# A change to a kernel

A Trainium2 kernel in raw Bass. Each change is traced through the code before it is run; then its result is given, and at the end why.

## The inputs

From the reference program:

~~~python
kernel_name = 'mk_xattn_ffn_d1_seqx_r4_6fd75a'
~~~

The reference program's inputs, by name, type and shape:

~~~text
x: float32 [1, 2048, 256]
ctx_1024: float32 [1, 1601, 256]
mask_BxS2_bk0: bool [1, 1601]
L0_xattn_ln_x_g: float32 [256]
L0_xattn_ln_x_b: float32 [256]
L0_xattn_ln_l_g: float32 [256]
L0_xattn_ln_l_b: float32 [256]
L0_xattn_q_gamma: float32 [64]
L0_xattn_k_gamma: float32 [64]
L0_xattn_W_q: float32 [256, 256]
L0_xattn_W_kv: float32 [256, 512]
L0_xattn_W_out: float32 [256, 256]
L0_xattn_b_out: float32 [256]
L0_ffn_w1: float32 [1024, 256]
L0_ffn_conv_w: float32 [1024, 1, 3]
L0_ffn_conv_b: float32 [1024]
L0_ffn_w2: float32 [256, 1024]
~~~

## The kernel

This version passes the check below. Parts that the changes do not touch are left out, as marked.

~~~python
from contextlib import ExitStack
import numpy as np
import concourse.bass as bass
from concourse import mybir
ALU = mybir.AluOpType
ACT = mybir.ActivationFunctionType
AX = mybir.AxisListType
F32 = mybir.dt.float32
F16 = mybir.dt.float16
BF16 = mybir.dt.bfloat16
I32 = mybir.dt.int32
U8 = mybir.dt.uint8
P = 128
# ... lines 14 to 26 left out
    def __init__(self, engine, sem, before=0, passed=None):
        self.engine, self.sem, self.before, self.n, self.passed = engine, sem, before, 0, passed
# ... lines 29 to 39 left out
):
    S, D = x.shape[1], x.shape[2]
    S2 = ctx_in.shape[1]
    DH = q_gamma.shape[0]
    INNER = w_q.shape[1]
    H = INNER // DH
    HID = w1.shape[0]
    T = S // P
# ... lines 48 to 53 left out
    NT = 2 * (XP + CP)
    QUAD = 4
    HP = H // 2
    OW = DH + 1
    CHUNK = 4 * P
    NCH = S // CHUNK
    SUB = CHUNK // P
    VW = 2 * DH + 1
# ... lines 62 to 72 left out
    with es:
        def sb(name, shape, dt):
            return es.enter_context(nc.sbuf_tensor(name, shape, dt))
        def sem(name):
            return es.enter_context(nc.semaphore(name))
        sc = [es.enter_context(nc.psum_tensor(f"sc{i}", [P, 2, 512], F32)) for i in range(2)]
        heads = es.enter_context(nc.psum_tensor("heads", [P, 2, 512], F32))
        bx = es.enter_context(nc.psum_tensor("bx", [P, 512], F32))
        by = es.enter_context(nc.psum_tensor("by", [P, 512], F32))
        bank = [sc[0][:, 0, :], sc[0][:, 1, :], sc[1][:, 0, :], sc[1][:, 1, :], heads[:, 0, :], heads[:, 1, :], bx[:, :], by[:, :]]
        xs = sb("xs", [P, NT, D], F32)
        att = xs[:, T:NT, :]
# ... lines 85 to 109 left out
        grow = sb("grow", [P, 2 * DH], F32)
# ... lines 111 to 118 left out
        rec = sb("rec", [P, 2, SUB], F32)
# ... lines 120 to 137 left out
        at[0] = 3 * QUAD * CHUNK
# ... lines 139 to 142 left out
        prob = view(QUAD * 2 * CHUNK).rearrange("p (k e c) -> p k e c", k=QUAD, e=2)
        rest = view(QUAD * CHUNK).bitcast(BF16).rearrange("p (k e c) -> p k e c", k=QUAD, e=2)
# ... lines 145 to 169 left out
        uq = [qf[:, 2 * HID + n * HID // 2:2 * HID + (n + 1) * HID // 2].bitcast(F16) for n in range(2)]
        ores = [cbuf[:, (2 + n) * BT * D:(3 + n) * BT * D].rearrange("p (t d) -> p t d", t=BT) for n in range(2)]
        probh = arena[:, 0:QUAD * 2 * CHUNK].bitcast(BF16).rearrange("p (k e c two) -> p k e c two", k=QUAD, e=2, two=2)[:, :, :, :, 1]
        names = """ln_in ln_ps ln_ready w_norm w_rest w_values w_proj mask_in row_zero w_ffn pairs_in ident_ready consts zero_ready count_step
            count_ready scale_ready limit_ready max_ps max_step max_taken qst_ready kq_ready shift_col shift_ps
            shift_ready kb_ready col_in stats_step rstd_step rstd_ready z_ready zt_ready
# ... lines 176 to 182 stand in the diff
        d_x = [sem(f"x_in{i}") for i in range(XP)]
        d_c = [sem(f"c_in{i}") for i in range(CFULL + 1)]
        scores_ready = [sem(f"scores_ready{j}") for j in range(QUAD)]
        exp_done = [sem(f"exp_done{j}") for j in range(QUAD)]
        rest_ready = [sem(f"rest_ready{j}") for j in range(QUAD)]
# ... lines 188 to 202 left out
        ut = [b[:, :, :].rearrange("p b c -> p (b c)") for b in (sc[0], heads, sc[1])]
        uqt = [t[:, 0:512].bitcast(F16) for t in ut]
        ob = [bank[7][:, 0:D], bank[6][:, 0:D]]
        def edge_bank(n):
            b = bank[7][:, D:D + 2 * J] if n == 0 else bank[5][:, 0:2 * J]
            return b.rearrange("p (j e) -> p j e", e=2)
# ... lines 209 to 214 stand in the diff
            return (n * FT + t) % 2 if n < NF - 1 else (2, 0, 1, 2)[t]
        by_dve = [(NF - 2) * FT + 3, (NF - 1) * FT + 2]
        def taken(m):
            if m in by_dve:
                return s[f"uq_late{by_dve.index(m)}"], 1
# ... lines 220 to 228 left out
        def wait(engine, name, value):
            if not isinstance(value, int) or value > 0:
                engine.wait_ge(s[name] if isinstance(name, str) else name, value)
# ... lines 232 to 237 left out
        def first_projections(engine, turn, finish, last=None):
# ... lines 239 to 267 left out
        def _(sp):
# ... lines 269 to 298 left out
            def stage_keys(g, n, i, first=False):
                for pr in range(2):
# ... lines 301 to 303 left out
                    sp.dma_start(kst[:, pr, :, :, :], kk[:, g, bass.ds(i * QUAD + 2 * pr, 2), :, :]).then_inc(k_staged[pr], 16)
# ... lines 305 to 359 left out
        def _(pool):
# ... lines 361 to 375 left out
            def norm_scale(n, kind):
# ... lines 377 to 379 left out
                if kind == "latent":
                    g.tensor_scalar(rs[:, 0, :], mv[:, :, 1], 1.0 + LN_EPS, LN_EPS * LN_EPS, ALU.mult, ALU.add).then_inc(s["rstd_step"], 1)
                else:
                    g.tensor_scalar(rs[:, 0, :], mv[:, :, 1], LN_EPS, None, ALU.add).then_inc(s["rstd_step"], 1)
# ... lines 384 to 391 left out
            def bias_to_rows(n):
                row = b_out.rearrange("(a t d) -> a t d", a=1, t=1)
                pool.wait_ge(s["z_ready"], n + 1)
                pool.dma_start(xs[:, 2 * n:2 * n + 2, :], row.to_broadcast([P, 2, D]), accum_op=ALU.add).then_inc(s["bias_in"], 16)
# ... lines 396 to 404 left out
            def prep_scale(b, cols=slice(0, 2)):
                pool.wait_ge(s["prep_step"], 4 * b + 4)
# ... lines 407 to 410 left out
            def inverse_scale(m, t):
                pool.wait_ge(s["scale_step"], steps_before(m) + 1)
                g.tensor_scalar(fu[:, 1, t:t + 1], fu[:, 0, t:t + 1], QUANT_EPS, 1.0 / 127.0, ALU.max, ALU.mult).then_inc(s["scale_pool"], 1)
                pool.wait_ge(s["scale_pool"], m + 1)
                g.tensor_tensor(fu[:, 2, t:t + 1], fu[:, 1, t:t + 1], shifts[:, 3:4], ALU.pow).then_inc(s["uscale_ready"], 1)
            def scale_back(n, t):
# ... lines 417 to 422 left out
                g.tensor_tensor(fu[:, 3, t:t + 1], fu[:, 1, t:t + 1], wmean[:, 1:2], ALU.mult).then_inc(s["scale_back"], 1)
            def split_wout():
                pool.wait_ge(s["w_rest"], 48)
                pool.wait_ge(s["out_ready"], 1)
# ... lines 427 to 429 left out
                g.tensor_tensor(wout16[:, 1, :, :], wout[:, :, :], wout16[:, 0, :, :], ALU.subtract).then_inc(s["wout_ready"], 1)
# ... lines 431 to 441 left out
        def _(dve):
# ... lines 443 to 459 left out
            def key_bias():
                dve.wait_ge(s["col_in"], 16 * (CFULL + 1))
                e.tensor_scalar(kb[:, T:NT], mcol[:, :], -MASKED, MASKED + SHIFT, ALU.mult, ALU.add).then_inc(s["kb_ready"], 1)
            def gamma_product():
# ... lines 464 to 469 left out
                e.tensor_scalar(counti[64:65, 1:2], grow[64:65, DH:DH + 1], float(DH) ** 0.5, SAFE,
                                ALU.mult, ALU.is_gt).then_inc(s["limit_ready"], 1)
# ... lines 472 to 495 left out
            def squares(n, g0, par):
# ... lines 497 to 499 left out
                e.tensor_scalar(ss[:, par, 0, :].rearrange("p (t g) -> p t g", t=2)[:, :, g0:],
                                ss[:, par, 1, :].rearrange("p (t g) -> p t g", t=2)[:, :, g0:],
                                1.0 / DH, RMS_EPS * RMS_EPS, ALU.mult, ALU.max).then_inc(s["ss_ready"], 1)
            def v_low(n):
                wait(dve, "vhi_ready", n + 1)
                slots = bass.ds(2 * n, 2)
                e.tensor_tensor(v[:, slots, :, DH + 1:VW], pv, v[:, slots, :, 0:DH], ALU.subtract).then_inc(s["vlo_ready"], 1)
            def normed_heads(n, g0, par):
                wait(dve, "rms_ready", n + 1)
                wait(dve, "qkt_ready", n)
                for t in range(2):
                    r = ss[:, par, 2, t * 2 * H + g0:(t + 1) * 2 * H]
                    last = e.tensor_tensor(qkn[:, t, g0:, :], raw[par][:, t, g0:, :],
                                           r.rearrange("p (g a) -> p g a", a=1).to_broadcast([P, 2 * H - g0, DH]), ALU.mult)
                last.then_inc(s["qkn_ready"], 1)
            def k_low(n):
                wait(dve, "kh_ready", n + 1)
                slots = kk[:, :, bass.ds(2 * n, 2), :, :]
                e.tensor_tensor(slots[:, :, :, 1, :], pk.rearrange("p t g c -> p g t c"), slots[:, :, :, 0, :], ALU.subtract).then_inc(s["kl_ready"], 1)
            def q_low(n):
                wait(dve, "qh_ready", n + 1)
                cols = bass.ds(n * 2 * P, 2 * P)
                e.scalar_tensor_tensor(out=ql[:, :, cols], in0=pq.rearrange("p g t c -> p g (t c)"), scalar=gq[:, 3:4],
                                       in1=qh[:, :, cols], op0=ALU.mult, op1=ALU.subtract).then_inc(s["ql_ready"], 1)
# ... lines 524 to 560 left out
            def settle(value):
                if not isinstance(value, int):
                    dve.sem_inc(s["passed"], 1)
# ... lines 564 to 570 left out
            def remainder(n, j):
                dve.wait_ge(exp_done[j], n + 1)
                e.scalar_tensor_tensor(out=rest[:, j, :, :], in0=prob[:, j, :, :], scalar=SHRINK, in1=probh[:, j, :, :],
                                       op0=ALU.mult, op1=ALU.subtract).then_inc(rest_ready[j], 1)
# ... lines 575 to 578 left out
            def weights_mean():
                dve.wait_ge(s["wsum_ps"], 1)
                step = Chain(dve, s["wmean_step"], 0)
                step(e.tensor_reduce(wmean[:, 2:4], bx[:, 0:4].rearrange("p (w n) -> p w n", w=2), AX.X, ALU.add))
                step(e.tensor_scalar(wmean[:, 0:2], wmean[:, 2:4], 1.0 / (HID * D), QUANT_EPS, ALU.mult, ALU.max))
                e.reciprocal(wmean[:, 2:4], wmean[:, 0:2]).then_inc(s["wmean_ready"], 2)
                dve.wait_ge(s["w_rest"], 48)
                e.tensor_scalar(cw[:, :, :], cw[:, :, :], wmean[:, 0:1], None, ALU.mult)
# ... lines 587 to 609 stand in the diff
            def tile_of(b, t):
                return xs[:, bass.ds(b * 2 + t, 1), :].rearrange("p a d -> p (a d)")
            def add_attention(b):
                dve.wait_ge(s["y_ps"], b + 1)
                e.scalar_tensor_tensor(out=pair_of_tiles(b), in0=rows_bank(b)[1].rearrange("p (t d) -> p t d", t=2), scalar=1.0 / WOUT_SCALE, in1=pair_of_tiles(b),
                                       op0=ALU.mult, op1=ALU.add).then_inc(s["x1_ready"], 1)
            def heads_low(b):
                dve.wait_ge(s["ot_high"], b + 1)
                settle(b)
                e.tensor_tensor(ot16[:, 1, :], rows_bank(b)[0], ot16[:, 0, :], ALU.subtract).then_inc(s["ot_ready"], 1)
            def row_stats(b, c0=0):
                dve.wait_ge(s["x1_ready"], b + 1)
                settle(b)
                for t in range(2):
                    e.bn_stats(fst[:, c0 + t, :], tile_of(b, t)).then_inc(s["prep_step"], 1)
            def row_moments(b, c0=0):
                dve.wait_ge(s["prep_step"], 4 * b + 2)
                settle(b)
                for t in range(2):
                    e.bn_aggr(fmv[:, c0 + t, :], fst[:, c0 + t, :]).then_inc(s["prep_step"], 1)
            def row_normed(b):
                dve.wait_ge(s["rstd2_ready"], b + 1)
                settle(b)
                for t in range(2):
                    last = e.tensor_scalar(y[:, t, :], tile_of(b, t), fmv[:, t, 0:1], frs[:, 1, t:t + 1], ALU.subtract, ALU.mult)
# ... lines 635 to 638 left out
            def row_scale(b):
                dve.wait_ge(s["row_step"], 7 * b + 2)
                e.tensor_scalar(fq[:, 1, 0:2], fq[:, 0, 0:2], QUANT_EPS, 1.0 / 127.0, ALU.max, ALU.mult).then_inc(s["row_step"], 1)
            def row_inverse(b):
                dve.wait_ge(s["row_step"], 7 * b + 3)
                e.reciprocal(fq[:, 2, 0:2], fq[:, 1, 0:2]).then_inc(s["row_step"], 1)
            def row_rounded(b):
                dve.wait_ge(s["row_step"], 7 * b + 4)
                settle(b)
                for t in range(2):
                    last = e.tensor_scalar(y[:, t, :], y[:, t, :], fq[:, 2, t:t + 1], ROUND, ALU.mult, ALU.add)
                last.then_inc(s["row_step"], 1)
            def row_scaled_back(b):
                dve.wait_ge(s["row_step"], 7 * b + 5)
                settle(b)
                for t in range(2):
                    last = e.tensor_scalar(y[:, t, :], y[:, t, :], ROUND, fq[:, 1, t:t + 1], ALU.subtract, ALU.mult)
# ... lines 656 to 660 left out
            def row_low(b):
                dve.wait_ge(s["row_step"], 7 * b + 7)
                e.tensor_tensor(dq16[:, 1, :, :], y, dq16[:, 0, :, :], ALU.subtract).then_inc(s["dq_ready"], 1)
            def last_keys(nq, i):
                n = nq * 2 - 2 + i
                slots = kk[:, :, bass.ds(2 * n, 2), :, :]
                src = pk_late[i].rearrange("p t g c -> p g t c")
                dve.wait_ge(s["qkt_ready"], n + 1)
                settle(n)
                dve.wait_ge(s["kh_ready"], n + 1)
                settle(n)
                e.tensor_tensor(slots[:, :, :, 1, :], src, slots[:, :, :, 0, :], ALU.subtract).then_inc(s["kl_ready"], 1)
            def unit_with_rows(nq, b, c, hp):
                first = nq * (b + HP)
                first_quad(first, b + HP - 1, c + hp, 1 - hp)
                remainder(first + 1, 0)
                heads_low(b)
                for j in range(1, QUAD):
                    remainder(first + 1, j)
# ... lines 680 to 682 left out
                remainder(first + 2, 0)
                remainder(first + 2, 1)
                remainder(first + 2, 2)
                row_normed(b)
                remainder(first + 2, 3)
                row_largest(b)
                row_scale(b)
                remainder(first + 3, 0)
                row_inverse(b)
                remainder(first + 3, 1)
                row_rounded(b)
                remainder(first + 3, 2)
                row_scaled_back(b)
                remainder(first + 3, 3)
                row_high(b)
                remainder(first + 4, 0)
                row_low(b)
                for j in range(1, QUAD):
                    remainder(first + 4, j)
            def first_two_units(nq):
                over(3, nq, remainders)
                remainder(nq, 0)
# ... lines 705 to 710 stand in the diff
                remainders(nq + 1)
                for w in range(2):
                    remainder(nq + 2 + w, 0)
                    remainder(nq + 2 + w, 1)
                    weights_clipped(w)
# ... lines 716 to 720 left out
                dve.wait_ge(s["bias_in"], 16 * XP)
            def keys_and_first_quads(nq):
# ... lines 723 to 729 left out
                    for j in range(1, QUAD):
# ... lines 731 to 733 left out
                    for j in range(1, QUAD):
                        remainder(2, j)
            def left_tap(n, j):
                dve.wait_ge(s["center_ready"], n * J + j + 1)
                c = ct[n % 3][:, j, 1:FB]
                e.scalar_tensor_tensor(out=c, in0=hb[(n * J + j) % 3][:, 0:FB - 1], scalar=cw[:, j, 0:1], in1=c,
                                       op0=ALU.mult, op1=ALU.add).then_inc(s["left_ready"], 1)
            def right_tap(n, j):
                dve.wait_ge(s["left_ready"], n * J + j + 1)
                c = ct[n % 3][:, j, 0:FB - 1]
                e.scalar_tensor_tensor(out=c, in0=hb[(n * J + j) % 3][:, 1:FB], scalar=cw[:, j, 2:3], in1=c,
                                       op0=ALU.mult, op1=ALU.add).then_inc(s["taps_done"], 1)
            def edge_products(n):
                dve.wait_ge(s["edge_ps"], n + 1)
                e.tensor_tensor(edges[:, :, :], edge_bank(n), cw[:, :, 0:3:2], ALU.mult).then_inc(s["edge_step"], 1)
            def edge_taps(n, k):
# ... lines 750 to 753 left out
                e.tensor_tensor(c, c, edges[:, js, :], ALU.add).then_inc(s["edge_done"], 1)
            def largest(n, t):
# ... lines 756 to 761 left out
                e.tensor_scalar(fu[:, 1, t:t + 1], fu[:, 0, t:t + 1], QUANT_EPS, 1.0 / 127.0, ALU.max, ALU.mult).then_inc(s["scale_step"], 1)
                dve.wait_ge(s["scale_step"], steps_before(m) + 2)
                e.reciprocal(fu[:, 2, t:t + 1], fu[:, 1, t:t + 1]).then_inc(s["uscale_late"], 1)
            def result(n, t):
# ... lines 766 to 769 left out
                e.scalar_tensor_tensor(out=ores[m // BT % 2][:, m % BT, :], in0=product_bank(n, t), scalar=fu[:, 3, t:t + 1], in1=xs[:, m, :],
                                       op0=ALU.mult, op1=ALU.add).then_inc(s["res_ready"], 1)
            def whole(n, t):
# ... lines 773 to 775 left out
                e.tensor_scalar(uq[t % 2], uqt[turned(n, t)], -HALF_AT, None, ALU.add).then_inc(taken(m)[0], 1)
            def late_shift(i):
# ... lines 778 to 780 left out
                e.scalar_tensor_tensor(out=fq[:, 1, cols], in0=fmv[:, cols, 0], scalar=-1.0, in1=frs[:, 1, cols], op0=ALU.mult, op1=ALU.mult).then_inc(late_step[i], 1)
# ... lines 782 to 784 left out
            def late_scale(i):
                dve.wait_ge(late_step[i], 2)
                e.tensor_scalar(fq[:, 1, 2 * i:2 * i + 2], fq[:, 0, 2 * i:2 * i + 2], QUANT_EPS, 1.0 / 127.0, ALU.max, ALU.mult).then_inc(late_step[i], 1)
            def late_inverted(i):
                dve.wait_ge(late_step[i], 3)
                e.reciprocal(fq[:, 2, 2 * i:2 * i + 2], fq[:, 1, 2 * i:2 * i + 2]).then_inc(late_inverse[i], 1)
            def late_scaled_back(i):
                dve.wait_ge(late_rounded[i], 1)
                for t in range(2):
                    c = 2 * i + t
                    last = e.tensor_scalar(y_late[i][:, t, :], y_late[i][:, t, :], ROUND, fq[:, 1, c:c + 1], ALU.subtract, ALU.mult)
# ... lines 796 to 798 left out
                e.tensor_copy(dq_late[i][:, 0, :, :], y_late[i]).then_inc(late_step[i], 1)
            def late_low(i):
                dve.wait_ge(late_step[i], 5)
                e.tensor_tensor(dq_late[i][:, 1, :, :], y_late[i], dq_late[i][:, 0, :, :], ALU.subtract).then_inc(s["dq_ready"], 1)
            def feed_forward():
                left_tap(0, 0)
# ... lines 805 to 810 stand in the diff
                left_tap(0, 3)
                right_tap(0, 1)
                right_tap(0, 2)
                right_tap(0, 3)
                add_attention(NB - 2)
                edge_taps(0, 0)
# ... lines 817 to 898 left out
            with dve.Else():
# ... lines 900 to 903 left out
                with dve.Else():
# ... lines 905 to 911 left out
                    for hp in range(HP):
                        with dve.Fori(0, T) as t:
# ... lines 914 to 916 left out
                            for eh in range(2):
                                m = (t + hp * T) * 2 + eh
                                e.memset(largest_score[:, 0:1], -3e38).then_inc(s["max_step"], 1)
                                with dve.Fori(0, nq) as i:
# ... lines 921 to 926 left out
                                    e.tensor_copy(mqs[64:65, :], mrow[64:65, bass.ds(i * (QUAD * P), QUAD * P)]).then_inc(s["kq_ready"], 1)
# ... lines 928 to 933 left out
                                e.tensor_scalar(y[:, 0, 0:1], largest_score[:, 0:1], -1.0, MASKED,
                                                ALU.mult, ALU.max).then_inc(s["shift_col"], 1)
# ... lines 936 to 941 left out
                with dve.Fori(0, NCH - 1) as c:
                    for hp in range(HP):
                        b = c * HP + hp
                        first = nq * (b + HP)
# ... lines 946 to 973 left out
        def _(act):
            a_ = nc.scalar
# ... lines 976 to 981 left out
            with nc.allow_non_contiguous_dma(reason="a few hundred numbers, one per partition"):
                for i in range(2):
                    act.dma_start(gq[i * DH:(i + 1) * DH, 0:1], q_gamma.rearrange("(d a) -> d a", a=1)).then_inc(s["w_norm"], 16)
                    act.dma_start(gq[i * DH:(i + 1) * DH, 1:2], k_gamma.rearrange("(d a) -> d a", a=1)).then_inc(s["w_norm"], 16)
            act.dma_start(grow[64:65, 0:DH], q_gamma.rearrange("(a d) -> a d", a=1)).then_inc(s["w_norm"], 16)
            act.dma_start(grow[64:65, DH:2 * DH], k_gamma.rearrange("(a d) -> a d", a=1)).then_inc(s["w_norm"], 16)
            act.wait_ge(s["ln_ps"], 1)
            a_.activation(lng[:, :, :, :].rearrange("p i c k -> p (i c k)"), bank[2][:, 0:4 * KD], ACT.Copy).then_inc(s["ln_ready"], 1)
# ... lines 990 to 1003 left out
            def square(n, g0, par):
                wait(act, "raw_ready", n + 1)
                wait(act, "ss_ready", 2 * n)
                a_.activation(sq[:, :, g0:, :], raw[par][:, :, g0:, :], ACT.Square).then_inc(s["sq_ready"], 1)
            def k_high(n):
                wait(act, "qkt_ready", n + 1)
                a_.activation(kk[:, :, bass.ds(2 * n, 2), 0, :], pk.rearrange("p t g c -> p g t c"), ACT.Copy).then_inc(s["kh_ready"], 1)
            def v_high(n):
                wait(act, "v_ps", n + 1)
                a_.activation(v[:, bass.ds(2 * n, 2), :, 0:DH], pv, ACT.Copy).then_inc(s["vhi_ready"], 1)
            def q_high(n):
                cols = bass.ds(n * 2 * P, 2 * P)
                a_.activation(qh[:, :, cols], pq.rearrange("p g t c -> p g (t c)"),
                              ACT.Copy, scale=gq[:, 3:4]).then_inc(s["qh_ready"], 1)
# ... lines 1018 to 1047 left out
            def settle(value):
                if not isinstance(value, int):
                    act.sem_inc(s["passed"], 1)
# ... lines 1051 to 1057 left out
            def last_high(nq, i):
                n = nq * 2 - 2 + i
                act.wait_ge(s["qkt_ready"], n + 1)
                settle(nq)
                a_.activation(kk[:, :, bass.ds(2 * n, 2), 0, :], pk_late[i].rearrange("p t g c -> p g t c"), ACT.Copy).then_inc(s["kh_ready"], 1)
            def weights_summed(n):
# ... lines 1064 to 1066 left out
                a_.activation(sizes, half, ACT.Abs, accum_out=wsum[:, n:n + 1]).then_inc(s["wabs_ready"], 1)
            def weights_rounded(w, half):
                src = (w1raw, w2raw)[w][:, half * (HID * D // P // 2):(half + 1) * (HID * D // P // 2)]
                act.wait_ge(s["wmean_ready"], 2)
                a_.activation(src, src, ACT.Identity, scale=wmean[:, 2 + w:3 + w], bias=shifts[:, 0:1]).then_inc(s["wround_ready"], 1)
            def weights_t(w, half):
                act.wait_ge(s["wt_ps"], w + 1)
                dst = w1t[:, half, :] if w == 0 else w2t[:, half * 4:(half + 1) * 4, :].rearrange("p j d -> p (j d)")
                a_.activation(dst, (bx if half == 0 else by)[:, :].bitcast(F16), ACT.Identity, bias=shifts[:, 1:2]).then_inc(s["wt_ready"], 1)
            def exponential(n, i, j):
                act.wait_ge(scores_ready[j], n + 1)
                settle(n)
                a_.activation(prob[:, j, :, :], sc[(j + 1) % 2][:, :, :], ACT.Exp, bias=kb[:, bass.ds(i * QUAD + j, 1)]).then_inc(exp_done[j], 1)
# ... lines 1080 to 1085 stand in the diff
            def rows_t(b):
                act.wait_ge(s["xd_ps"], b + 1)
                for t in range(2):
                    last = a_.activation(xd[:, :, :, bass.ds(b * 2 * P + t * P + 1, P)],
                                         rows_bank(b)[0].bitcast(F16).rearrange("p (t k e c) -> p t k e c", t=2, k=KD, e=2)[:, t, :, :, :], ACT.Copy)
                last.then_inc(s["xd_ready"], 1)
            def first_two_units(nq):
                if isinstance(nq, int):
                    over(2, nq - 3, lambda i: exponentials(i, i))
                else:
                    with act.If(nq > XP // 2 + 1):
                        over(2, nq - 3, lambda i: exponentials(i, i))
                exponentials(nq - 3, nq - 3)
                weights_summed(0)
                exponential(nq - 2, nq - 2, 0)
                exponential(nq - 2, nq - 2, 1)
                weights_summed(1)
                exponential(nq - 2, nq - 2, 2)
                exponential(nq - 2, nq - 2, 3)
                weights_summed(2)
                exponential(nq - 1, nq - 1, 0)
                exponential(nq - 1, nq - 1, 1)
# ... lines 1108 to 1114 stand in the diff
                weights_rounded(0, 1)
                exponential(nq + 1, 1, 2)
                weights_rounded(1, 0)
                exponential(nq + 1, 1, 3)
                weights_rounded(1, 1)
                over(2, nq - 2, lambda i: exponentials(nq + i, i))
                for w in range(2):
                    exponential(nq * 2 - 2 + w, nq - 2 + w, 0)
                    exponential(nq * 2 - 2 + w, nq - 2 + w, 1)
                    weights_t(w, 0)
                    exponential(nq * 2 - 2 + w, nq - 2 + w, 2)
                    exponential(nq * 2 - 2 + w, nq - 2 + w, 3)
# ... lines 1127 to 1133 stand in the diff
                rows_t(b)
            def center(n, j):
                act.wait_ge(s["h_ps"], n * J + j + 1)
                if n > 2:
                    act.wait_ge(s["ut_ps"], (n - 2) * FT)
                a_.activation(ct[n % 3][:, j, :], hb[(n * J + j) % 3], ACT.Identity, scale=cw[:, j, 1:2],
# ... lines 1140 to 1143 left out
            def silu(n, k):
                act.wait_ge(s["edge_done"], n * FT + k + 1)
                c = ct[n % 3][:, 2 * k:2 * k + 2, :]
                a_.activation(c, c, ACT.Silu).then_inc(s["u_ready"], 1)
            def quantize(n, t):
# ... lines 1149 to 1154 left out
                a_.activation(uf[t % 2], ut[turned(n, t)], ACT.Identity, scale=fu[:, 2, t:t + 1], bias=shifts[:, 0:1]).then_inc(s["uf_ready"], 1)
            def whole(n, t):
# ... lines 1157 to 1159 left out
                a_.activation(uq[t % 2], uqt[turned(n, t)], ACT.Identity, bias=shifts[:, 1:2]).then_inc(s["uq_ready"], 1)
            def late_heads_t(i):
                b = NB - 2 + i
                act.wait_ge(s["ot_ps"], b + 1)
                a_.activation(ot_late[i].rearrange("p t k c -> p (t k c)"), rows_bank(b)[0], ACT.Copy).then_inc(s["ot_ready"], 1)
            def late_norm(i):
                b = NB - 2 + i
                act.wait_ge(late_step[i], 1)
                for t in range(2):
                    c = 2 * i + t
                    last = a_.activation(y_late[i][:, t, :], xs[:, b * 2 + t, :], ACT.Identity, scale=frs[:, 1, c:c + 1], bias=fq[:, 1, c:c + 1])
                last.then_inc(late_normed[i], 1)
            def late_rounding(i):
                act.wait_ge(late_inverse[i], 1)
                for t in range(2):
                    last = a_.activation(y_late[i][:, t, :], y_late[i][:, t, :], ACT.Identity, scale=fq[:, 2, 2 * i + t:2 * i + t + 1], bias=shifts[:, 2:3])
                last.then_inc(late_rounded[i], 1)
# ... lines 1177 to 1182 stand in the diff
                late_heads_t(1)
                a_.activation(largest_score[:, 0:1], halves[:, 0:1], ACT.Silu)
                center(0, 4)
                silu(0, 0)
                silu(0, 1)
                center(0, 5)
# ... lines 1189 to 1234 left out
            with act.If(quads + look < XP // 2 + 2):
                fixed = XP // 2 + 1
                act.wait_ge(s["kb_ready"], 1)
                exponential(0, 0, 0)
                exponential(0, 0, 1)
                last_high(fixed, 0)
                exponential(0, 0, 2)
                exponential(0, 0, 3)
                exponentials(1, 1)
                last_high(fixed, 1)
                first_two_units(fixed)
                for b in range(HP * (NCH - 1)):
                    unit(fixed, b)
                feed_forward()
            with act.Else():
# ... lines 1250 to 1253 left out
                with act.If(look < 1):
                    exponentials(0, 0)
# ... lines 1256 to 1267 left out
        def _(pe):
            t_ = nc.tensor
# ... lines 1270 to 1276 left out
            t_.transpose(bank[2][:, 0:4 * KD], lnrow, ident[0:4 * KD, 0:4 * KD]).then_inc(s["ln_ps"], 1)
# ... lines 1278 to 1331 left out
            def weights_total():
                pe.wait_ge(s["wabs_ready"], 4)
                t_.matmul(bx[:, 0:4], ones[:, :], wsum[:, :], start=True, stop=True).then_inc(s["wsum_ps"], 1)
            def transpose_weights(w):
# ... lines 1336 to 1338 left out
                for j in range(J):
                    for k in range(KD):
# ... lines 1341 to 1344 left out
                        dst = (bx if half == 0 else by)[:, :].bitcast(F16)[:, col * P:(col + 1) * P]
# ... lines 1346 to 1348 left out
            def transpose_heads(b):
                pe.wait_ge(s["heads_done"], (b // HP + 1) * HP)
# ... lines 1351 to 1354 left out
                last.then_inc(s["ot_ps"], 1)
            def out_project(b):
                pe.wait_ge(s["ot_ready"], b + 1)
                wait(pe, "x1_ready", b)
# ... lines 1359 to 1365 left out
                last.then_inc(s["y_ps"], 1)
            def transpose_rows(b):
                pe.wait_ge(s["dq_ready"], b + 1)
# ... lines 1369 to 1374 left out
            def path(nq):
                fixed = isinstance(nq, int)
                def settle():
                    if not fixed:
                        pe.sem_inc(s["passed"], 1)
# ... lines 1380 to 1389 left out
                settle()
                def last_keys(i):
                    n = nq * 2 - 2 + i
                    pe.wait_ge(s["qkn_ready"], n + 1)
                    settle()
                    for t in range(2):
                        for g in range(HP):
                            last = t_.transpose(pk_late[i][:, t, g, :], qkn[:, t, H + 2 * g:H + 2 * g + 2, :].rearrange("p e d -> p (e d)"), ident[:, :])
                    last.then_inc(s["qkt_ready"], 1)
                def all_operands():
                    pe.wait_ge(s["kl_ready"], nq * 2)
                    settle()
                    pe.wait_ge(s["vlo_ready"], nq * 2)
                    settle()
                def largest_scores():
                    pe.wait_ge(s["lnt_ready"], nq * 2)
                    settle()
                    pe.wait_ge(s["kl_ready"], nq * 2 - 2)
                    settle()
                    pe.wait_ge(s["ql_ready"], XP)
                    pe.wait_ge(s["raw_ready"], nq * 2)
                    settle()
# ... lines 1412 to 1414 left out
                    for hp in range(HP):
                        with pe.Fori(0, T) as t:
                            pe.wait_ge(s["qst_ready"], t + hp * T + 1)
                            settle()
                            for eh in range(2):
                                m = (t + hp * T) * 2 + eh
                                rows = slice(eh * DH, (eh + 1) * DH)
                                with pe.Fori(0, nq) as i:
                                    pe.wait_ge(s["kq_ready"], nq * m + i + 1)
                                    settle()
                                    for n, (q_, k_) in enumerate(((0, 0), (1, 0), (0, 1))):
                                        t_.matmul(bank[0], qst[rows, q_, :], kqs[rows, k_, :], start=(n == 0), stop=False)
                                    t_.matmul(bank[0], ones[64:65, :], mqs[64:65, :], start=False, stop=True).then_inc(s["max_ps"], 1)
                                pe.wait_ge(s["shift_col"], m + 1)
                                t_.transpose(bank[1][:, 0:P], y[:, 0, 0:P], ident[:, :]).then_inc(s["shift_ps"], 1)
                    pe.wait_ge(s["shift_ready"], T * H)
                def score(c, hp, n, j, shifted, begins=False):
                    if begins:
                        pe.wait_ge(q_staged[hp], c * 32 + 32)
                        settle()
                    if j % 2 == 0:
                        pe.wait_ge(k_staged[j // 2], n * 16 + 16)
                        settle()
                    wait(pe, exp_done[(j + 2) % QUAD], n + j // 2)
                    settle()
                    for r, (k_, q_) in enumerate(((0, 0), (0, 1), (1, 0))):
                        for eh in range(2):
                            rows = slice(eh * DH, (eh + 1) * DH)
                            last = t_.matmul(sc[(j + 1) % 2][:, eh, :], kst[rows, j // 2, j % 2, k_, :], qs[rows, hp, q_, :],
                                             start=(r == 0), stop=(r == 2 and not shifted))
                    if shifted:
                        for eh in range(2):
                            last = t_.matmul(sc[(j + 1) % 2][:, eh, :], one16[0:1, :], shrow[0:1, hp * 2 + eh, bass.ds(c * CHUNK, CHUNK)],
                                             start=False, stop=True)
                    last.then_inc(scores_ready[j], 1)
                def values(hp, n, i, j, first, last_tile):
                    pe.wait_ge(rest_ready[j], n + 1)
                    for eh in range(2):
                        row = vt[:, bass.ds(i * (QUAD * H) + j * H + hp * 2 + eh, 1), :].rearrange("p a n -> p (a n)")
# ... lines 1454 to 1469 stand in the diff
                        pe.wait_ge(s["kl_ready"], nq * 2 - 2)
                        settle()
                    values(hp, n, i, 0, first, False)
                    values(hp, n, i, 1, False, False)
                    if between is not None:
# ... lines 1475 to 1481 left out
                def rows_and_first_products(n):
                    transpose_rows(NB - 3)
                    for j in (0, 2):
                        pe.wait_ge(exp_done[j], n + 1)
                        settle()
                    hidden(0, 0)
                    hidden(0, 1)
                def attention(shifted):
                    score(0, 0, 0, 0, shifted, True)
                    pe.wait_ge(s["raw_ready"], nq * 2)
                    settle()
# ... lines 1493 to 1495 left out
                    settle()
                    pe.wait_ge(s["ql_ready"], XP)
                    score(0, 0, 0, 1, shifted)
                    for hp in range(HP):
# ... lines 1500 to 1508 left out
                        quad(0, hp, hp, base + nq - 1, nq - 1, False, (0, 1) if hp == 0 else (1, 0), shifted).then_inc(s["out_ready"], 1)
                        if hp == 0:
                            weights_total()
                    pe.wait_ge(s["wout_ready"], 1)
                    def unit(cc, hp, nxt):
# ... lines 1514 to 1521 left out
                        quad(c, hp, b + HP, base + nq - 1, nq - 1, False, nxt, shifted, (rows_and_first_products, None) if nxt == () else (transpose_rows, b)).then_inc(s["out_ready"], 1)
                    for cc in range(NCH - 1):
                        unit(cc, 0, (cc + 1, 1))
                        unit(cc, 1, (cc + 2, 0) if cc < NCH - 2 else ())
                return largest_scores, attention
            def hidden(n, j):
# ... lines 1528 to 1531 left out
                for k in range(KD):
                    for w in range(2):
                        last = t_.matmul(hb[m % 3], w1t[:, k, j * P:(j + 1) * P], xd[:, k, w, n * FB + 1:n * FB + 1 + FB],
# ... lines 1535 to 1540 left out
            def hidden_edges(n):
                pe.wait_ge(s["xd_ready"], min(NB, 2 * n + 3) if n else NB - 2)
                if n == 1:
                    pe.wait_ge(s["x1_ready"], NB)
# ... lines 1545 to 1554 left out
            def tokens_first(n, t):
                m = n * FT + t
                if m < 2:
                    pe.wait_ge(s["x1_ready"], NB - 1 + m)
# ... lines 1559 to 1582 left out
            def late_heads_first(i):
                b = NB - 2 + i
                pe.wait_ge(s["heads_done"], NCH * HP)
# ... lines 1586 to 1588 left out
                last.then_inc(s["ot_ps"], 1)
            def late_project(i):
                b = NB - 2 + i
                pe.wait_ge(s["ot_ready"], b + 1)
# ... lines 1593 to 1595 left out
                last.then_inc(s["y_ps"], 1)
            def late_rows_first(i):
                b = NB - 2 + i
                pe.wait_ge(s["dq_ready"], b + 1)
# ... lines 1600 to 1605 left out
            def feed_forward():
# ... lines 1607 to 1618 left out
                pe.wait_ge(s["x1_ready"], NB - 1)
# ... lines 1620 to 1702 left out
~~~

## The check

Each version is built for the chip and then run in the instruction-level simulator with its race detector on. The run must end, and the outputs must be finite and agree with the reference within bounds. A version can fail by a data race, a semaphore race, a deadlock, NaN or inf, wrong values, a read of memory that it has not written, or a refusal by the build. The simulator fills memory that was never written with NaN and refuses most reads of bytes that still belong to an earlier tile.

## Change 1, to the kernel above

~~~diff
--- before.py
+++ after.py
@@ -176,7 +176,7 @@
             lnt_ready v_ps proj_ready raw_ready vhi_ready vlo_ready sq_ready ss_ready rms_ready qkn_ready
             qkt_ready kh_ready kl_ready qh_ready ql_ready wabs_ready wsum_ps wmean_step
             wmean_ready wround_ready wq_ready wt_ps wt_ready out_ready rec_step
-            heads_done ot_ps ot_high ot_ready y_ps wout_step wout_ready bias_in x1_ready prep_step rstd2_step
+            heads_done heads_free low_sums ot_ps ot_high ot_ready y_ps wout_step wout_ready bias_in x1_ready prep_step rstd2_step
             rstd2_ready dq_ready xd_ps xd_ready h_ps edge_ps center_ready left_ready taps_done edge_step edge_done
             u_ready row_step ut_ps scale_step scale_pool scale_back uscale_ready uscale_late uf_ready uqt_ps uq_ready uq_late0 uq_late1 o_ps res_ready pad_done passed""".split()
         s = {n: sem(n) for n in names}
@@ -209,6 +209,8 @@
         def product_bank(n, t):
             return ob[t % 2 if n == NF - 1 else 0]
         row_banks = [(bx[:, :], by[:, :]), (bank[0], bank[1]), (bank[4], bank[5])]
+        wide = heads[:, :, 0:(SUB - 1) * VW].rearrange("p e (s n) -> p e s n", n=VW)
+        both = y.rearrange("p t d -> p (t d)")[:, 0:2 * (SUB - 1) * DH].rearrange("p (e s d) -> p e s d", e=2, d=DH)
         def rows_bank(b):
             return row_banks[max(0, b - NB + 3) if isinstance(b, int) else 0]
         def turned(n, t):
@@ -587,23 +589,33 @@
             def remainders(n):
                 for j in range(QUAD):
                     remainder(n, j)
-            wide = heads[:, :, 0:SUB * OW].rearrange("p e (s n) -> p e s n", n=OW)
             def sums_inverted(v):
-                dve.wait_ge(s["out_ready"], v + 1)
-                e.reciprocal(rec[:, :, :], wide[:, :, :, DH]).then_inc(s["rec_step"], 1)
+                dve.wait_ge(s["low_sums"], v + 1)
+                e.reciprocal(rec[:, :, :], heads[:, :, DH:(SUB - 1) * VW + DH + 1:VW]).then_inc(s["rec_step"], 1)
             def heads_weighed(v, c, hp):
                 dst = att[:, bass.ds(c * SUB, SUB), hp * 2 * DH:(hp + 1) * 2 * DH].rearrange("p s (e d) -> p e s d", e=2)
                 dve.wait_ge(s["rec_step"], v + 1)
                 settle(v)
+                e.tensor_tensor(dst[:, :, SUB - 1, :], heads[:, :, (SUB - 1) * VW:(SUB - 1) * VW + DH],
+                                rec[:, :, SUB - 1:SUB].to_broadcast([P, 2, DH]), ALU.mult)
                 for eh in range(2):
-                    last = e.tensor_tensor(dst[:, eh, :, :], wide[:, eh, :, 0:DH],
-                                           rec[:, eh, :].rearrange("p (s a) -> p s a", a=1).to_broadcast([P, SUB, DH]), ALU.mult)
+                    last = e.tensor_tensor(both[:, eh, :, :], wide[:, eh, :, 0:DH], both[:, eh, :, :], ALU.add)
+                last.then_inc(s["heads_free"], 1)
+            def sums_weighed(v, c, hp):
+                dst = att[:, bass.ds(c * SUB, SUB), hp * 2 * DH:(hp + 1) * 2 * DH].rearrange("p s (e d) -> p e s d", e=2)
+                dve.wait_ge(s["heads_free"], v + 1)
+                settle(v)
+                for eh in range(2):
+                    last = e.tensor_tensor(dst[:, eh, 0:SUB - 1, :], both[:, eh, :, :],
+                                           rec[:, eh, 0:SUB - 1].rearrange("p (s a) -> p s a", a=1).to_broadcast([P, SUB - 1, DH]), ALU.mult)
                 last.then_inc(s["heads_done"], 1)
             def first_quad(n, v, c, hp):
                 remainder(n, 0)
                 sums_inverted(v)
                 heads_weighed(v, c, hp)
-                for j in range(1, QUAD):
+                remainder(n, 1)
+                sums_weighed(v, c, hp)
+                for j in range(2, QUAD):
                     remainder(n, j)
             def pair_of_tiles(b):
                 return xs[:, bass.ds(b * 2, 2), :]
@@ -705,6 +717,7 @@
                 sums_inverted(0)
                 heads_weighed(0, 0, 0)
                 remainder(nq, 1)
+                sums_weighed(0, 0, 0)
                 weights_mean()
                 remainder(nq, 2)
                 remainder(nq, 3)
@@ -805,6 +818,7 @@
                 right_tap(0, 0)
                 sums_inverted(NCH * HP - 1)
                 heads_weighed(NCH * HP - 1, NCH - 1, HP - 1)
+                sums_weighed(NCH * HP - 1, NCH - 1, HP - 1)
                 edge_products(0)
                 left_tap(0, 1)
                 left_tap(0, 2)
@@ -1080,6 +1094,12 @@
             def exponentials(n, i):
                 for j in range(QUAD):
                     exponential(n, i, j)
+            def low_sums(v):
+                act.wait_ge(s["out_ready"], v + 1)
+                settle(v)
+                wait(act, "heads_done", v)
+                wait(act, "dq_ready", v - 1)
+                a_.activation(both, wide[:, :, :, OW:VW], ACT.Copy).then_inc(s["low_sums"], 1)
             def heads_high(b):
                 act.wait_ge(s["ot_ps"], b + 1)
                 a_.activation(ot16[:, 0, :], rows_bank(b)[0], ACT.Copy).then_inc(s["ot_high"], 1)
@@ -1108,7 +1128,11 @@
                 weights_summed(3)
                 exponential(nq - 1, nq - 1, 2)
                 exponential(nq - 1, nq - 1, 3)
-                exponentials(nq, 0)
+                exponential(nq, 0, 0)
+                exponential(nq, 0, 1)
+                low_sums(0)
+                exponential(nq, 0, 2)
+                exponential(nq, 0, 3)
                 weights_rounded(0, 0)
                 exponential(nq + 1, 1, 0)
                 exponential(nq + 1, 1, 1)
@@ -1127,7 +1151,11 @@
                     weights_t(w, 1)
             def unit(nq, b):
                 first = nq * (b + HP)
-                exponentials(first, 0)
+                exponential(first, 0, 0)
+                exponential(first, 0, 1)
+                low_sums(b + HP - 1)
+                exponential(first, 0, 2)
+                exponential(first, 0, 3)
                 heads_high(b)
                 exponentials(first + 1, 1)
                 over(2, nq, lambda i: exponentials(first + i, i))
@@ -1177,6 +1205,7 @@
             def feed_forward():
                 center(0, 0)
                 center(0, 1)
+                low_sums(NCH * HP - 1)
                 center(0, 2)
                 center(0, 3)
                 late_heads_t(0)
@@ -1454,16 +1483,19 @@
                         for sub in range(SUB):
                             hi = probh[:, j, eh, sub * P:(sub + 1) * P]
                             lo = rest[:, j, eh, sub * P:(sub + 1) * P]
-                            o = heads[:, eh, sub * OW:(sub + 1) * OW]
-                            t_.matmul(o, hi, row[:, 0:OW], start=first and sub == 0, stop=False, skip_group_check=True)
-                            t_.matmul(o[:, 0:DH], hi, row[:, OW:VW], start=False, stop=False, skip_group_check=True)
+                            o = heads[:, eh, sub * VW:sub * VW + OW]
+                            if sub < SUB - 1:
+                                t_.matmul(heads[:, eh, sub * VW:(sub + 1) * VW], hi, row[:, 0:VW], start=first and sub == 0, stop=False, skip_group_check=True)
+                            else:
+                                t_.matmul(o, hi, row[:, 0:OW], start=False, stop=False, skip_group_check=True)
+                                t_.matmul(o[:, 0:DH], hi, row[:, OW:VW], start=False, stop=False, skip_group_check=True)
                             mm = t_.matmul(o, lo, row[:, 0:OW], start=False, stop=last_tile, skip_group_check=True)
                     return mm
                 def quad(c, hp, unit, n, i, first, nxt, shifted, between=None):
                     score(c, hp, n, 2, shifted)
                     score(c, hp, n, 3, shifted)
                     if first:
-                        wait(pe, "heads_done", unit)
+                        wait(pe, "heads_free", unit)
                     if first and isinstance(unit, int) and unit == 0:
                         pe.wait_ge(s["vlo_ready"], nq * 2)
                         settle()
~~~

### Trace

1. The hunks in order.
- Names: semaphores `heads_free`, `low_sums` are added.
- `wide` moves to file level with pitch `VW` and `SUB-1` blocks; `both` is a view of `y`.
- DVE: `sums_inverted` waits on `low_sums`. `heads_weighed` is split: it now ends in `heads_free`, and a new `sums_weighed` ends in `heads_done`. `first_quad` puts `remainder(n, 1)` between them.
- DVE `first_two_units` and `feed_forward` gain `sums_weighed`.
- ACT: new `low_sums`, reading `heads` (banks 4, 5) and writing `both`. It is called in `first_two_units`, `unit` and `feed_forward`.
- PE `values`: three sub-blocks take one matmul of `VW` columns, the last keeps two. `quad` waits on `heads_free`.

2. Sizes. The view `"p (t k e c) -> p t k e c", t=2, k=KD, e=2` over 1024 fp16 slots with c=128 gives KD=2, so D=256. `unit(cc, 0..)`, `unit(cc, 1..)` give HP=2 and H=4. `att` stores `hp*2*DH:(hp+1)*2*DH` within D columns, and the eh row halves `eh * DH` fit 128 partitions, so DH=64. Then OW=65, VW=129, SUB=4. The last block of `heads` ends at 3·129+65=452, within the 512 fp32 of one bank. `both` takes 2·3·64=384 of the 512 elements of `y` per partition. The slice `DH:(SUB-1)*VW+DH+1:VW` is 64, 193, 322, 451: four sums, matching `rec` [P,2,4].

3. Does the accumulation still hold? `row` is high values 0:64, the one column 64 and low values 65:129 (`v_low` writes `DH+1:VW`). For sub 0 of the first tile, `start=first and sub == 0` clears bits over the whole bank on all four quadrants, which is the zero region in the Trainium skill's PSUM page. Sub 1 (129:258), sub 2 (258:387) and sub 3 (387:452) find clear bits and overwrite. Sub 3's second matmul on 387:451 and each `lo` matmul then add. Later tiles add throughout. Columns 65:129 of each of the first three blocks hold only hi·vlo. The two eh values lie in separate banks. Every column later read has been written.

4. Do columns OW:VW lack a stop? Their matmul has `stop=False` always; only `lo` on `o` carries `stop=last_tile`. The Trainium skill says `last_mm` has no observable effect, and the calls carry `skip_group_check=True`. The numbers do not depend on it; a small builder risk remains.

5. The arithmetic. `low_sums` copies hi·vlo to `both`; `heads_weighed` writes sub 3 as (full sum)·rec and `both = wide[0:DH] + both`; `sums_weighed` multiplies `both` by `rec[:, eh, 0:3]` into `dst[:, eh, 0:3, :]`. This equals the former product.

6. Operands. ACT reads PSUM [P,2,3,64] with strides 512, 129, 1 and writes fp32 SBUF. Each DVE op has one PSUM input at most (`heads` with `rec`, `wide` with `both`), and the other inputs start at partition 0. The broadcast `rec[:, :, SUB-1:SUB]` is [P,2,1] to [P,2,64]. All legal. `y`'s definition is left out; `y` is used as a whole [P,2,D] operand in `row_low`, so the flattening fits a contiguous view.

7. Is bank 4/5 raced? For unit v: PE's final matmul increments `out_ready` to v+1; ACT waits for it and increments `low_sums`; DVE `sums_inverted` waits for v+1, then `rec_step`, then the reads of `heads`, the last of which increments `heads_free` to v+1. PE's unit v+1 first waits `heads_free` ≥ v+1. ACT's and DVE's reads are serialized, and the last one precedes PE's write. `sums_weighed` reads only `both` and `rec`, so the earlier release is sound.

8. Is `y` raced? `unit(nq, b)` calls `low_sums(b+1)`. For b=0, v=1: `heads_done` ≥ 1, so `sums_weighed(0)` has finished reading; `dq_ready` ≥ 0 is vacuous because `row_normed(0)` comes later. For b=3, v=4: `heads_done` ≥ 4 and `dq_ready` ≥ 3, so `row_low(2)`, the last reader of `y` for rows 2, has completed. In the last, v=NB-1 (NCH·HP=NB), `dq_ready` ≥ NB-2, exactly what `row_low(NB-3)` gives. In the other direction `row_normed(b)` overwrites `y` after `sums_weighed(b+1)`, and between them DVE's own wait on `x1_ready` in `row_stats(b)`, raised by the later DVE instruction of `add_attention(b)`, covers those reads. Read-after-write on DVE: `sums_weighed` waits `heads_free`, and `heads_weighed` waits `rec_step`. `rec` is rewritten only after `low_sums(v+1)`, which waits `heads_done` v+1.

9. Earlier users of `y`. `low_sums(0)` writes `y` at the start of unit 1, where rows first wrote it in unit 2. The printed early user is the largest-score path (`y[:, 0, 0:P]` read by PE); PE issues unit 0 afterwards, having waited `shift_ready`, so `out_ready` 1 orders it. Whether `y` overlaps raw weights or another arena view lies in omitted lines. That the largest-score path already uses `y` does not settle it; no overlap is shown.

10. Is there a cycle? ACT order at unit start: exp 0, exp 1, `low_sums(v)`, exp 2, exp 3. PE issues the next unit's scores for j=0, 1 as `nxt` in the previous unit's last quad, so exp 0 and 1 need nothing new. `out_ready` needs `rest_ready` for the previous unit's last quad, from DVE remainders before `first_quad`. DVE then does `remainder(n,0)` (exp 0), `sums_inverted` (after ACT), and `remainder(n,1)` (exp 1, already issued). PE's `score` 2, 3 need exp 0 and 1 and the staged keys (`k_staged[1]`), then `heads_free`. No loop closes. ACT's `dq_ready` wait needs `row_low` of the previous unit, placed at quad first+4, which does not depend on the new call.

11. The first and last units. In `first_two_units`, `weights_rounded(0, 0)` follows `low_sums(0)` and waits `wmean_ready`; DVE reaches `weights_mean` after `sums_weighed(0)`, so it is fed. In `feed_forward`, ACT does `center(0,0)`, `center(0,1)`, `low_sums(NB-1)`; PE issues `hidden(0,0)` and `hidden(0,1)` from `rows_and_first_products` within the last quad. DVE's `right_tap(0, 0)` precedes `sums_inverted` and needs only `center(0,0)`. Later PE users wait `heads_done` ≥ NCH·HP, after all reads.

12. Semaphores. `low_sums` is raised by ACT alone, `heads_free` and `heads_done` by DVE alone, one per unit and monotonic. The two dynamic waits after `settle(v)` in `low_sums` have no `settle` of their own; `normed_heads` likewise issues two plain waits in a row, though whether its n is dynamic is not printed. What `settle` guards is not visible.

13. Weighing. The riskiest new access is ACT's write of `both` into `y`; `wait(act, "dq_ready", v - 1)` with `wait(act, "heads_done", v)` closes it for the printed users. Left over are an unseen alias of `y` in unit 1, the unsettled waits and the missing stop. None is shown to fail, so the forecast is a pass.

Verdict before the run: it passes the check (chance of passing: 81 in 100).

### Result

The version passed the check.

## Why change 1 passed

A near version failed with a data race:

~~~text
PsumBankConflict: PSUM bank conflict (core 0): Activation READ(heads) and the earlier DVE READ(heads) both use PSUM bank 4, partitions 0-31, and nothing orders them: the earlier instruction is DVE instruction #169 and engine Activation is only synchronized with DVE instructions through #167.
Prior Instruction I-1253 : DVE Reciprocal wait:S[out_ready]>=1 out=[dt.float32@rec_set:[[8, 128], [1, 8]]] in=[dt.float32@heads_set+64:[[1024, 128], [512, 2], [129, 4]]]  update:S[rec_step]++1
[cut]
~~~

From that version to this one:

~~~diff
--- before.py
+++ after.py
@@ -591,5 +591,5 @@
                     remainder(n, j)
             def sums_inverted(v):
-                dve.wait_ge(s["out_ready"], v + 1)
+                dve.wait_ge(s["low_sums"], v + 1)
                 e.reciprocal(rec[:, :, :], heads[:, :, DH:(SUB - 1) * VW + DH + 1:VW]).then_inc(s["rec_step"], 1)
             def heads_weighed(v, c, hp):
@@ -599,6 +599,4 @@
                 e.tensor_tensor(dst[:, :, SUB - 1, :], heads[:, :, (SUB - 1) * VW:(SUB - 1) * VW + DH],
                                 rec[:, :, SUB - 1:SUB].to_broadcast([P, 2, DH]), ALU.mult)
-                dve.wait_ge(s["low_sums"], v + 1)
-                settle(v)
                 for eh in range(2):
                     last = e.tensor_tensor(both[:, eh, :, :], wide[:, eh, :, 0:DH], both[:, eh, :, :], ALU.add)
~~~

The easiest place to break was two engines reading `heads` in the same unit. ACT's `low_sums` reads `wide[:, :, :, OW:VW]`. DVE reads the four sums at `heads[:, :, DH:(SUB - 1) * VW + DH + 1:VW]`, the last block, and `wide[:, eh, :, 0:DH]`. The columns differ, but the banks are the same two.

The deciding rule is in the PSUM skill page: two engines on one bank and quadrant collide, read against read included, at disjoint columns too. The message reports a breach of it.

`dve.wait_ge(s["low_sums"], v + 1)` in `sums_inverted` puts all of DVE's reads after ACT's. `wait(act, "heads_done", v)` puts ACT's next read after DVE's previous ones, and PE refills the banks only after `heads_free`.

In the near version `sums_inverted` waited on `out_ready`, as ACT does, and the `low_sums` wait came only before the additions into `both`. The Reciprocal, DVE #169, and ACT's read were then both released by `out_ready`. Activation was ordered only through DVE #167, hence the conflict on bank 4, partitions 0-31. The additions were still ordered, so that later wait protected `both` and the additions' own reads of the bank, but not the two DVE reads before it.

Before change 1 no ACT read of `heads` is printed for this stage.

The trace in hindsight. The forecast was right. Step 7 decided it: it follows `out_ready`, ACT, `low_sums`, then DVE's first read, and closes with `heads_free`. Step 13 ranked the write into `y` as the riskier access, while the near run broke on the bank reads that step 7 had closed.

One phrase of step 1 is wrong, without effect on the forecast: `wide` moves to the body of the kernel function, beside `row_banks`, not to file level. 

The pass settles, for the paths run in the simulator, the missing stop on columns `OW:VW` (step 4) and an alias of `y` in unit 1 (step 9). Steps 9 and 12 and the early `nxt` scores of step 10 rested on left-out lines. A chip run: not run.

To carry over. When part of a PSUM evacuation moves to a second engine, check that the first engine's reads of that bank and quadrant, from the earliest on and not just its use of the handed-over data, are ordered against the second engine's, for instance by a wait of either one for the other, even where both only read disjoint columns.
